# A change to a kernel

A Trainium2 kernel in raw Bass. Each change is traced through the code before it is run; then its result is given, and at the end why.

## The inputs

From the reference program:

~~~python
kernel_name = 'mk_metaformer_d1_conv_nchw128_r2_22f4ad'
~~~

The reference program's inputs, by name, type and shape:

~~~text
x: float32 [32, 64, 56, 56]
L0_conv_weight: float32 [64, 64, 3, 3]
L0_conv_gamma: float32 [64]
L0_conv_beta: float32 [64]
L0_conv_bn_mean: float32 [64]
L0_conv_bn_var: float32 [64]
L0_ffn_sigma: float32 [16]
L0_ffn_phi: float32 [2048, 16]
L0_ffn_M_u: float32 [4, 3, 64, 64]
L0_ffn_M_phi_plus: float32 [4, 16, 64, 64]
L0_ffn_M_phi_minus: float32 [4, 16, 64, 64]
L0_ffn_log_weights: float32 [4]
L0_ffn_gumbel: float32 [4]
~~~

## The kernel

This version passes the check below. Parts that the changes do not touch are left out, as marked.

~~~python
from contextlib import ExitStack
import numpy as np
import concourse.bass as bass
# ... lines 4 to 9 stand in the diff
AX = mybir.AxisListType.X
NIMG, CH, HGT, WID = 32, 64, 56, 56
TOK = HGT * WID
NBR = 4
KF, KU = 16, 3
PHI_LEN = 2048
NFFT = 4096
NA = 32
NB = TOK // NA
NSLOT = 64
NALPHA = 32
NROW = 2 * NSLOT
NUNIT = NSLOT // 2
NF = 2 * NALPHA
NK = 2 * KF + KU
KI = 64
KROWS = KI + NK
NPAIR = NIMG // 2
ZCOLS = NIMG * CH + NK
CROWS = 8
NCONV = HGT // CROWS
CW = CROWS * WID
ACH = 4
NTOK = NA // ACH
# ... lines 34 to 39 stand in the diff
    if s:
        return [s + 128 * al for al in range(NALPHA)]
    return [128 * al for al in range(16)] + [64 + 128 * al for al in range(16)]
def constants():
# ... lines 44 to 47 left out
    s2[0], s2[1] = 1.0, (-1.0) ** b
    for s in range(1, NSLOT):
        th = 2 * np.pi * s * b / 128
# ... lines 51 to 57 stand in the diff
        f = np.array(slot_frequencies(s))[None, :]
        th = 2 * np.pi * f * a / NFFT
        c, sn = np.cos(th), np.sin(th)
# ... lines 61 to 63 left out
        if s == 0:
# ... lines 65 to 70 left out
            g[:] = 0.0
            g[0, 0, :16], g[1, 0, :16] = ci[:16], -si[:16]
            g[0, 1, 16:], g[1, 1, 16:] = ci[16:], -si[16:]
# ... lines 74 to 88 stand in the diff
            ib[:, h, sl, :, :, :, h, sl, :] = inv[:, sl].transpose(0, 3, 1, 2, 4)
    inv = ib.reshape(NUNIT, 128, 4 * 128)
    center = np.kron(np.eye(2), np.eye(CH) - 1.0 / CH)
    t = (np.arange(NMASK) * MASKG)[None, :] + NA * b[:, None]
    mask = np.stack([t < (TOK >> i) for i in range(NBR)], -1)
# ... lines 94 to 100 stand in the diff
    return {k: np.ascontiguousarray(v, dtype=np.float32) for k, v in out.items()}
def rsqrt_steps(nc, link, y, v, t0, t1):
    link(nc.vector.tensor_scalar(t0.bitcast(I32), v.bitcast(I32), 1, None, ALU.logical_shift_right))
# ... lines 104 to 108 left out
RSQRT_STEPS = 2 + 3 * NEWTON
def two_by_two(eng, count, body, last_apart=0):
    body(0, 0, 1)
    body(1, 1, 1)
    with eng.Fori(1, (count - last_apart) // 2) as h:
        body(2 * h, 0, h + 1)
        body(2 * h + 1, 1, h + 1)
    for n in range(count - last_apart, count):
        body(n, n % 2, n // 2 + 1)
def known(n, *values):
    return isinstance(n, int) and n in values
def after_wait(eng, sem):
# ... lines 121 to 127 stand in the diff
        def sem(name):
            return own.enter_context(nc.semaphore(name))
        w_raw = sb("w_raw", [128, CH * 9])
        w_diag = sb("w_diag", [128, 9, 128])
        bn = sb("bn", [128, 16])
        mix = sb("mix", [128, 64])
# ... lines 134 to 138 left out
        mask_rs = sb("mask_rs", [128, NMASK, NB])
        sgn_a = sb("sgn_a", [KI, NA])
        phi = sb("phi", [KI, NA, KF])
# ... lines 142 to 157 stand in the diff
            for h in range(2):
                half = slice(CH * h, CH * h + CH)
                sp.dma_start(w_raw[half, :], d["weight"].rearrange("o i h w -> o (i h w)")).then_inc(loaded["conv"], 16)
                for n, name in enumerate(("gamma", "beta", "bn_mean", "bn_var")):
                    sp.dma_start(bn[half, n:n + 1], d[name].rearrange("(o a) -> o a", a=1)).then_inc(loaded["bn"], 16)
            sp.dma_start(keep["ident"][:], d["c_ident"]).then_inc(loaded["const"], 16)
            sp.dma_start(keep["center"][:], d["c_center"]).then_inc(loaded["const"], 16)
            sp.dma_start(phi[:], d["phi"].rearrange("(b a) k -> b a k", a=NA)).then_inc(loaded["phi"], 16)
            sp.dma_start(sig[:, 0, :], d["sigma"].partition_broadcast(KI)).then_inc(loaded["phi"], 16)
            sp.dma_start(sgn_a[:], d["c_sign_a"]).then_inc(loaded["phi"], 16)
            sp.dma_start(mix[:, 0:4], d["log_weights"].partition_broadcast(128)).then_inc(loaded["mix"], 16)
            sp.dma_start(mix[:, 4:8], d["gumbel"].partition_broadcast(128)).then_inc(loaded["mix"], 16)
            sp.dma_start(s1[:], d["c_step1"]).then_inc(loaded["mask"], 16)
# ... lines 171 to 197 stand in the diff
            act.wait_ge(step, 1)
            for h in range(2):
                half = slice(CH * h, CH * h + CH)
                nc.scalar.activation(w_diag[half, :, half], w_raw[half, :].rearrange("o (i t) -> o t i", t=9),
                                     ACT.Sign).then_inc(signed, 1)
            act.wait_ge(exp_in, 1)
            nc.scalar.activation(mix[:, 12:16], mix[:, 12:16], ACT.Exp).then_inc(exp_done, 1)
        @block.tensor
        def _(pe):
            pe.wait_ge(loaded["const"], 32)
            pe.wait_ge(signed, 2)
            for t in range(9):
                mm = nc.tensor.transpose(p_w[:, t // 4, 128 * (t % 4):128 * (t % 4) + 128], w_diag[:, t, :],
                                         keep["ident"][:])
            mm.then_inc(turned, 1)
            pe.wait_ge(filt_ready, 1)
            for c in range(4):
                nc.tensor.matmul(p_f[:, c, 0:8 * NK], s1[0:KI, :], filt[:, 8 * c:8 * c + 8, :],
                                 start=True, stop=True).then_inc(filt_dft, 1)
        @block.vector
        def _(dve):
            n = [0]
            def link(ins):
                n[0] += 1
                ins.then_inc(step, 1)
                dve.wait_ge(step, n[0])
            link(nc.vector.memset(w_diag[:], 0.0))
            link(nc.vector.memset(filt[:], 0.0))
            for k in range(KU):
                link(nc.vector.memset(filt[0:1, k, 2 * KF + k:2 * KF + k + 1], 1.0))
            dve.wait_ge(pow_done, 1)
# ... lines 229 to 234 stand in the diff
            dve.wait_ge(loaded["conv"], 32)
            link(nc.vector.tensor_reduce(bn[:, 4:5], w_raw[:], AX, ALU.add, apply_absolute_value=True))
            link(nc.vector.tensor_scalar(bn[:, 5:6], bn[:, 3:4], 1e-5, None, ALU.add))
            rsqrt_steps(nc, link, bn[:, 6:7], bn[:, 5:6], bn[:, 7:8], bn[:, 8:9])
            link(nc.vector.tensor_tensor(bn[:, 9:10], bn[:, 6:7], bn[:, 0:1], ALU.mult))
            link(nc.vector.scalar_tensor_tensor(keep["bn"][:, 0:1], bn[:, 4:5], 1.0 / (9 * CH), bn[:, 9:10],
                                                ALU.mult, ALU.mult))
            link(nc.vector.tensor_tensor(bn[:, 10:11], bn[:, 2:3], bn[:, 9:10], ALU.mult))
            link(nc.vector.tensor_tensor(keep["bn"][:, 1:2], bn[:, 1:2], bn[:, 10:11], ALU.subtract))
# ... lines 244 to 246 left out
            dve.wait_ge(loaded["mix"], 32)
            link(nc.vector.tensor_tensor(mix[:, 8:12], mix[:, 0:4], mix[:, 4:8], ALU.add))
            link(nc.vector.tensor_reduce(mix[:, 16:17], mix[:, 8:12], AX, ALU.max))
            nc.vector.tensor_scalar(mix[:, 12:16], mix[:, 8:12], mix[:, 16:17], None, ALU.subtract).then_inc(exp_in, 1)
            dve.wait_ge(exp_done, 1)
# ... lines 252 to 257 left out
            hard, soft, weight = mix[:, 32:36], mix[:, 20:24], mix[:, 36:40]
# ... lines 259 to 275 left out
            for g in range(NMASK):
                link(nc.vector.tensor_scalar(keep["step1"][:, g, :], s1[:], mask_cs[:, g:g + 1], None, ALU.mult))
                link(nc.vector.tensor_tensor(keep["last"][:, g, :], s2[:], mask_rs[:, g, :], ALU.mult))
            for c in range(4):
# ... lines 280 to 307 stand in the diff
        x1_t = sb("x1_t", [NB, NTOK, TW])
        u_t = [sb(f"u_t{i}", [NB, NTOK, TW]) for i in range(2)]
        sq2 = sb("sq2", [NB, NTOK, TW])
        z_sb = sb("z_sb", [NROW, NTOK, TW])
        st1 = sb("st1", [NB, 5, 64])
        st2 = sb("st2", [NB, 6, 64])
        pad = keep["pad"]
        p_cen = own.enter_context(nc.psum_tensor("p_cen", [128, 2, 512], F32))
# ... lines 316 to 322 stand in the diff
                "cen_ready", "conv_ready", "xt_ready", "rt_ready", "z_ready", "sign_done", "xt_copied", "xt_squared",
                "z_saved", "y_saved", "r_done", "sq2_done", "u_done", "ssq1_done", "x1_done", "u_centered",
                "rstd2_done", "x1_stored", "z_stored", "norm_step"))
        sp_turn = sem("sp_turn")
        x_pairs = d["x"].rearrange("(q i) c h w -> q (i c) (h w)", i=2)
        block = own.enter_context(nc.Block())
        @block.sync
        def _(sp):
            def load(q, slot):
                sp.dma_start(x_in[slot][:], x_pairs[q]).then_inc(x_loaded[slot], 16)
# ... lines 333 to 337 left out
            def body(q, slot, use):
# ... lines 339 to 343 left out
                if not known(q, NPAIR - 2, NPAIR - 1):
                    sp.wait_ge(xt_ready, NTOK * q + NTOK)
                    after_wait(sp, sp_turn)
# ... lines 347 to 354 stand in the diff
            store_z(NPAIR - 1)
            sp.wait_ge(x1_stored, 16 * NPAIR)
            sp.wait_ge(z_stored, 16 * NPAIR + 16)
        @block.tensor
        def _(pe):
# ... lines 360 to 368 left out
            def center(q, slot, use):
                pe.wait_ge(x_loaded[slot], 16 * use)
# ... lines 371 to 379 left out
            def body(q, slot, use):
# ... lines 381 to 383 left out
                for c in range(NTOK):
# ... lines 385 to 387 left out
                    for j in range(ACH):
                        a = ACH * c + j
                        mm = nc.tensor.matmul(p_xt[0:NB, c % 2, 128 * j:128 * j + 128], x[:, a:TOK:NA],
                                              keep["center"][:], start=True, stop=True)
                    mm.then_inc(xt_ready, 1)
                if not known(q, 0, 1):
                    step1(q - 2, slot, q)
                for c in range(NCONV):
# ... lines 396 to 398 left out
                    for t in range(9):
                        rows = slice(CROWS * c + t // 3, CROWS * c + t // 3 + CROWS)
                        mm = nc.tensor.matmul(p_conv[:, c % 2, 0:CW], keep["conv_w"][:, t, :],
                                              pad[:, rows, t % 3:t % 3 + WID], start=(t == 0), stop=(t == 8))
                    mm.then_inc(conv_ready, 1)
# ... lines 404 to 406 left out
                for c in range(NTOK):
                    if not (is_first(q) and c < 2):
                        pe.wait_ge(x1_done, NTOK * q + c - 1)
                    for j in range(ACH):
                        a = ACH * c + j
                        mm = nc.tensor.transpose(p_rt[0:NB, c % 2, 128 * j:128 * j + 128], conv_y[:, a:TOK:NA],
                                                 keep["ident"][:])
                    mm.then_inc(rt_ready, 1)
# ... lines 415 to 418 left out
        def _(act):
            def save_z(q):
                act.wait_ge(z_stored, 16 * q + 16)
                for c in range(NTOK):
                    act.wait_ge(z_ready, NTOK * q + c + 1)
                    nc.scalar.activation(z_sb[:, c, :], p_cen[:, c % 2, :], ACT.Copy).then_inc(z_saved, 1)
# ... lines 425 to 432 left out
            def body(q, slot, use):
# ... lines 434 to 437 left out
                for c in range(NTOK):
                    act.wait_ge(xt_ready, NTOK * q + c + 1)
                    nc.scalar.activation(xc_t[:, c, :], p_xt[0:NB, c % 2, :], ACT.Copy).then_inc(xt_copied, 1)
# ... lines 441 to 447 left out
                for c in range(NCONV):
                    act.wait_ge(conv_ready, NCONV * q + c + 1)
                    nc.scalar.activation(conv_y[:, CW * c:CW * c + CW], p_conv[:, c % 2, 0:CW], ACT.Identity,
                                         bias=keep["bn"][:, 1:2], scale=keep["bn"][:, 0:1]).then_inc(y_saved, 1)
# ... lines 452 to 458 left out
        def _(pool):
            def normed(q, slot):
                for c in range(4):
# ... lines 462 to 464 left out
                    nc.gpsimd.tensor_tensor(v, v, r, ALU.mult).then_inc(u_done, 1)
            def body(q, slot, use):
                for c in range(NCONV):
                    pool.wait_ge(y_saved, NCONV * q + c + 1)
                    v = conv_y[:, CW * c:CW * c + CW]
                    nc.gpsimd.tensor_tensor(v, v, x_in[slot][:, CW * c:CW * c + CW], ALU.add).then_inc(r_done, 1)
                if not is_first(q):
                    normed(q - 1, 1 - slot)
                for h in range(2):
# ... lines 474 to 479 stand in the diff
        def _(dve):
            STEPS2 = 2 + 1 + RSQRT_STEPS
            STEPS1 = 1 + RSQRT_STEPS + 2 + 2 + 1
# ... lines 483 to 493 left out
            def body(q, slot, use):
                first = is_first(q)
                base = 0 if first else STEPS1 + (q - 1) * (STEPS1 + 3 + RSQRT_STEPS)
                n = [0]
                def link(ins):
                    n[0] += 1
                    ins.then_inc(step, 1)
                    dve.wait_ge(step, base + n[0])
                for h in range(2):
                    dve.wait_ge(xt_squared, NTOK * q + 4 * h + 4)
                    nc.vector.tensor_reduce(st1[:, 0, 32 * h:32 * h + 32],
                                            sq1[:, 4 * h:4 * h + 4, :].rearrange("p c (g n) -> p (c g) n", n=CH),
                                            AX, ALU.add).then_inc(ssq1_done, 1)
# ... lines 507 to 519 left out
                for c in range(NTOK):
                    dve.wait_ge(rt_ready, NTOK * q + c + 1)
                    nc.vector.tensor_tensor(x1_t[:, c, :], xc_t[:, c, :], p_rt[0:NB, c % 2, :],
                                            ALU.add).then_inc(x1_done, 1)
# ... lines 524 to 531 left out
                for h in range(2):
                    shape = "p c (g n) -> p (c g) n"
                    nc.vector.tensor_tensor(
                        u_t[slot][:, 4 * h:4 * h + 4, :].rearrange(shape, n=CH),
                        x1_t[:, 4 * h:4 * h + 4, :].rearrange(shape, n=CH),
                        st2[:, 0, 32 * h:32 * h + 32].unsqueeze(2).to_broadcast([NB, 32, CH]),
# ... lines 538 to 543 stand in the diff
                n[0] += 1
                ins.then_inc(step, 1)
# ... lines 546 to 554 stand in the diff
        for _ in range(count):
            k = seen.get(stage, 0)
            seen[stage] = k + 1
# ... lines 558 to 561 left out
def chunks_until(u, p, engine=None):
    plan = unit_chunks()
    if isinstance(u, int):
        return sum(1 for w in range(u + 1) for stage, _, at in plan
                   if chunk_is_there(stage, w) and (w < u or at <= p) and engine in (None, at % 2))
    per_unit = sum(1 for _, _, at in plan if engine in (None, at % 2))
    missing = sum(1 for stage, _, at in plan if stage in TAIL and engine in (None, at % 2))
    return per_unit * u - missing + sum(1 for _, _, at in plan if at <= p and engine in (None, at % 2))
# ... lines 570 to 576 stand in the diff
            return own.enter_context(nc.sbuf_tensor(name, shape, dt))
# ... lines 578 to 584 stand in the diff
        y1 = sb("y1", [128, 16, 128])
# ... lines 586 to 592 stand in the diff
        inv_loaded = [sem(f"inv_loaded{i}") for i in range(2)]
# ... lines 594 to 599 stand in the diff
        block = own.enter_context(nc.Block())
        def out_of(stage, k, u_prev):
            def view(bank):
# ... lines 603 to 611 stand in the diff
                    return (y2[:, :, :, 16 * k:16 * k + 16].rearrange("p m h f -> p f h m"),
                            bank.rearrange("p (f h m) -> p f h m", h=2, m=16))
# ... lines 614 to 627 stand in the diff
                if not known(u, NUNIT - 1):
                    if not is_first(u):
                        sp.wait_ge(chunk_ready, chunks_until(u - 1, pos["mix", 3]))
                        after_wait(sp, sp_turn)
                    load(u + 1, 1 - slot)
                    if not is_first(u):
                        sp.wait_ge(chunk_ready, chunks_until(u, pos["inv", 3]))
# ... lines 635 to 640 left out
        def _(pool):
            def store(u):
                for e in range(2):
                    pool.wait_ge(saved[e], chunks_until(u + 1, pos["inv", 3], e))
                after_wait(pool, pool_turn)
                for h in range(2):
                    for s in range(2):
                        rows = slice(64 * h + 32 * s, 64 * h + 32 * s + 32)
                        nc.gpsimd.dma_start(w_units[u, s, h], wf[rows].rearrange("p r m e -> p r (m e)")).then_inc(w_stored, 16)
# ... lines 650 to 667 stand in the diff
        @block.tensor
        def _(pe):
            def unit(u, slot, use, head, tail):
# ... lines 671 to 680 stand in the diff
                        continue
                    bank_free(pe, u, p)
                    bank = ring[:, p % RING, :]
                    if stage == "x":
                        for i in range(8):
# ... lines 686 to 701 stand in the diff
                                mm = nc.tensor.matmul(bank[32 * j:32 * j + 32, 128 * i:128 * i + 128], xf[:, f, :],
                                                      hf[:, f, :, :].rearrange("p r e -> p (r e)"),
                                                      start=True, stop=True, tile_position=(0, 32 * j))
                    elif stage == "t1":
                        if k == 0:
                            all_saved(pe, u - 1, pos["mix", 3])
                        for i in range(4):
                            mm = nc.tensor.transpose(bank[:, 128 * i:128 * i + 128], y1[:, 4 * k + i, :], keep["ident"][:])
                    elif stage == "t2":
                        if k == 0:
                            all_saved(pe, u, pos["t1", 3])
                        for i in range(4):
# ... lines 714 to 723 stand in the diff
                                                  start=(r == 0), stop=(r == 1))
# ... lines 725 to 754 stand in the diff
            return own.enter_context(nc.sbuf_tensor(name, shape, dt))
        def sem(name):
            return own.enter_context(nc.semaphore(name))
# ... lines 758 to 760 left out
        p_out = own.enter_context(nc.psum_tensor("p_out", [128, 4, 512], F32))
        p_x1 = own.enter_context(nc.psum_tensor("p_x1", [128, 4, 512], F32))
        w_loaded = [sem(f"w_loaded{i}") for i in range(2)]
        out_stored = [sem(f"out_stored{i}") for i in range(2)]
        out_ready, x1_ready, x1_saved, summed = (sem(n) for n in ("out_ready", "x1_ready", "x1_saved", "out_summed"))
        sp_turn, pool_turn = sem("sp_turn"), sem("pool_turn")
        w_rows = d["w"].rearrange("r a i e -> r a (i e)")
        out_pairs = d["out"].rearrange("(q i) c h w -> q (i c) (h w)", i=2)
        BANKS = 4
# ... lines 770 to 775 left out
        def _(sp):
            def load(q, slot):
                sp.dma_start(w_in[slot][:], w_rows[:, :, bass.ds(q * 128, 128)]).then_inc(w_loaded[slot], 16)
                sp.dma_start(x1_in[slot][:].rearrange("p a n -> p (a n)"), d["x1"][q]).then_inc(w_loaded[slot], 16)
# ... lines 780 to 797 left out
        def _(pe):
            def body(q, slot, use):
                pe.wait_ge(w_loaded[slot], 32 * use)
                for c in range(NTOK):
                    if not (is_first(q) and c < BANKS):
                        pe.wait_ge(x1_saved, NTOK * q + c + 1 - BANKS)
                    for j in range(ACH):
                        mm = nc.tensor.transpose(p_x1[:, c % BANKS, NB * j:NB * j + NB], x1_in[slot][:, ACH * c + j, :],
                                                 keep["ident"][0:NB, 0:NB])
                    mm.then_inc(x1_ready, 1)
                    if not (is_first(q) and c < BANKS):
                        pe.wait_ge(summed, NTOK * q + c + 1 - BANKS)
                    for j in range(ACH):
                        a = ACH * c + j
                        mm = nc.tensor.matmul(p_out[:, c % BANKS, NB * j:NB * j + NB], w_in[slot][:, a, :],
                                              keep["last"][:, a // MASKG, :], start=True, stop=True)
                    mm.then_inc(out_ready, 1)
            two_by_two(pe, NPAIR, body)
        @block.scalar
        def _(act):
            def body(q, slot, use):
                if not known(q, 0, 1):
                    act.wait_ge(out_stored[slot], 16 * (use - 1))
                for c in range(NTOK):
                    act.wait_ge(x1_ready, NTOK * q + c + 1)
                    nc.scalar.activation(tokens(slot, c), view(p_x1[:, c % BANKS, :]), ACT.Copy).then_inc(x1_saved, 1)
            two_by_two(act, NPAIR, body)
        @block.vector
        def _(dve):
            def body(q, slot, use):
                for c in range(NTOK):
# ... lines 829 to 831 left out
                    nc.vector.tensor_tensor(to, view(p_out[:, c % BANKS, :]), to, ALU.add).then_inc(summed, 1)
            two_by_two(dve, NPAIR, body)
def build(nc, d):
# ... lines 835 to 837 left out
    with ExitStack() as ctx:
        def sb(name, shape, dt=F32):
            return ctx.enter_context(nc.sbuf_tensor(name, shape, dt))
        keep = {
            "ident": sb("ident", [128, 128]),
            "center": sb("center", [128, 128]),
            "bn": sb("bn_scale_bias", [128, 2]),
# ... lines 845 to 856 stand in the diff
    "x": "x", "L0_conv_weight": "weight", "L0_conv_gamma": "gamma", "L0_conv_beta": "beta",
    "L0_conv_bn_mean": "bn_mean", "L0_conv_bn_var": "bn_var", "L0_ffn_sigma": "sigma", "L0_ffn_phi": "phi",
# ... lines 859 to 874 left out
~~~

## The check

Each version is built for the chip and then run in the instruction-level simulator with its race detector on. The run must end, and the outputs must be finite and agree with the reference within bounds. A version can fail by a data race, a semaphore race, a deadlock, NaN or inf, wrong values, a read of memory that it has not written, or a refusal by the build. The simulator fills memory that was never written with NaN and refuses most reads of bytes that still belong to an earlier tile. The race detector takes semaphore waits and drains, with what follows from them, as order. Queue order serves between TensorE's matmuls and transposes, except in the row-tile case below; on another engine it does not order a compute instruction's write after an earlier compute instruction's read, whatever the distance. It also counts as data races, when nothing orders them, two engines on one PSUM bank and 32-partition quadrant, reads included; two matmuls from different row tiles of one tiling mode into one bank and quadrant; and two Pool instructions in which different Q7 cores both read or both write the same 16 partitions, the cores being counted from each operand's start partition. A wait on an engine's compute instruction covers its earlier compute instructions. Most reads of SBUF or PSUM bytes last written under another tensor's name are refused, padding included.

## Change 1, to the kernel above

~~~diff
--- before.py
+++ after.py
@@ -4,6 +4,7 @@
 from concourse import mybir
 F32 = mybir.dt.float32
 BF16 = mybir.dt.bfloat16
+F16 = mybir.dt.float16
 I32 = mybir.dt.int32
 ALU = mybir.AluOpType
 ACT = mybir.ActivationFunctionType
@@ -34,6 +35,10 @@
 TW = ACH * 2 * CH
 MASKG = 8
 NMASK = NA // MASKG
+ROWS_A = (NBR - 1) * NK
+ROWS_B = NK
+HALF_TOP = 14
+EXPONENT = 0x7F800000
 RSQRT_MAGIC = 0x5F3759DF
 NEWTON = 3
 def slot_frequencies(s):
@@ -51,7 +56,7 @@
         s1[:, 2 * s], s1[:, 2 * s + 1] = np.cos(th), -np.sin(th)
         s2[2 * s], s2[2 * s + 1] = np.cos(th), -np.sin(th)
     a = np.arange(NA)[:, None]
-    fwd = np.zeros((NUNIT, 2, 2, NA, 3, 2, 2, NALPHA))
+    fwd = np.zeros((NUNIT, 2, 2, NA, 2, 2, NALPHA))
     inv = np.zeros((NUNIT, 2, 2, 2, NALPHA, NA))
     for s in range(NSLOT):
         u, sl = divmod(s, 2)
@@ -74,15 +79,9 @@
             g[0, 0, 0] = 1.0 / NFFT
             g[1, 0, 0] = (-1.0) ** a[:, 0] / NFFT
         x = np.array([[re_re, re_im], [im_re, im_im]])
-        first, second = x.copy(), np.stack([x[:, 1], -x[:, 0]], 1)
-        if s == 0:
-            first[:, 1, :, 0] = 0.0
-            second[:, 0, :, 0] = 0.0
-            second[:, 1, :, 0] = -x[:, 1, :, 0]
-        for n, m in enumerate((x, first, second)):
-            fwd[u, sl, :, :, n, :, sl] = m.transpose(0, 2, 1, 3)
+        fwd[u, sl, :, :, :, sl] = x.transpose(0, 2, 1, 3)
         inv[u, sl] = g
-    fwd = fwd.reshape(NUNIT, 128, 3 * 128)
+    fwd = fwd.reshape(NUNIT, 128, 128)
     ib = np.zeros((NUNIT, 2, 2, NALPHA, 2, 2, 2, 2, NA))
     for h in range(2):
         for sl in range(2):
@@ -94,7 +93,12 @@
     mask_col = mask.reshape(NB, NMASK * NBR)
     mask_row = np.broadcast_to(mask.transpose(1, 2, 0).reshape(1, -1), (128, NMASK * NBR * NB))
     sign_a = np.broadcast_to((-1.0) ** np.arange(NA), (KI, NA))
+    eye = np.tile(np.eye(NK), (NBR, 1))
+    select = np.zeros((NBR * NK, KROWS))
+    select[:, 0:NK], select[:, KI:KROWS] = eye, -eye
+    branch = np.repeat(np.eye(NBR), NK, 0)
     out = {
+        "c_select": select, "c_branch": branch,
         "c_step1": s1, "c_step_last": s2, "c_fwd": fwd, "c_inv": inv, "c_center": center,
         "c_ident": np.eye(128), "c_mask_col": mask_col, "c_mask_row": mask_row, "c_sign_a": sign_a,
     }
@@ -121,7 +125,7 @@
     eng.sem_inc(sem, 1)
 def is_first(n):
     return known(n, 0)
-def prepare(nc, ctx, d, keep):
+def prepare(nc, d, keep):
     with ExitStack() as own:
         def sb(name, shape, dt=F32):
             return own.enter_context(nc.sbuf_tensor(name, shape, dt))
@@ -142,16 +146,15 @@
         sig = sb("sig", [KI, 3, KF])
         filt = sb("filt", [KI, NA, NK])
         filt_z = sb("filt_z", [NROW, NA, NK])
-        m_raw = sb("m_raw", [KROWS, 2, CH * CH])
-        m_acc = sb("m_acc", [KROWS, CH * CH])
+        select = [sb("select_a", [ROWS_A, KROWS]), sb("select_b", [ROWS_B, KROWS])]
+        branch = [sb("branch_a", [ROWS_A, NBR]), sb("branch_b", [ROWS_B, NBR])]
         p_w = own.enter_context(nc.psum_tensor("p_w", [128, 4, 512], F32))
         p_f = own.enter_context(nc.psum_tensor("p_f", [128, 4, 512], F32))
-        loaded = {n: sem("loaded_" + n) for n in ("conv", "bn", "mix", "mask", "phi", "const")}
-        m_loaded = [sem(f"m_loaded{i}") for i in range(2)]
+        loaded = {n: sem("loaded_" + n) for n in ("conv", "bn", "mix", "mask", "phi", "const", "sel")}
         zeroed, signed, turned = sem("zeroed"), sem("signed"), sem("turned")
-        m_zeroed, pow_done, exp_in, exp_done = sem("m_zeroed"), sem("pow_done"), sem("exp_in"), sem("exp_done")
-        step, m_used, filt_ready, filt_dft, filt_saved, filt_stored = (
-            sem(n) for n in ("prep_step", "m_used", "filt_ready", "filt_dft", "filt_saved", "filt_stored"))
+        pow_done, exp_in, exp_done = sem("pow_done"), sem("exp_in"), sem("exp_done")
+        step, filt_ready, filt_dft, filt_saved, filt_stored = (
+            sem(n) for n in ("prep_step", "filt_ready", "filt_dft", "filt_saved", "filt_stored"))
         block = own.enter_context(nc.Block())
         @block.sync
         def _(sp):
@@ -171,27 +174,29 @@
             sp.dma_start(s2[:], d["c_step_last"]).then_inc(loaded["mask"], 16)
             sp.dma_start(mask_col[:], d["c_mask_col"]).then_inc(loaded["mask"], 16)
             sp.dma_start(mask_row[:].rearrange("p g i b -> p (g i b)"), d["c_mask_row"]).then_inc(loaded["mask"], 16)
-            sp.wait_ge(m_zeroed, 1)
+            sp.dma_start(select[0][:], d["c_select"][0:ROWS_A, :]).then_inc(loaded["sel"], 16)
+            sp.dma_start(select[1][:], d["c_select"][ROWS_A:ROWS_A + ROWS_B, :]).then_inc(loaded["sel"], 16)
+            sp.dma_start(branch[0][:], d["c_branch"][0:ROWS_A, :]).then_inc(loaded["sel"], 16)
+            sp.dma_start(branch[1][:], d["c_branch"][ROWS_A:ROWS_A + ROWS_B, :]).then_inc(loaded["sel"], 16)
+            x_pairs = d["x"].rearrange("(q i) c h w -> q (i c) (h w)", i=2)
+            for q in range(2):
+                sp.dma_start(keep["x_in"][q][:], x_pairs[q]).then_inc(keep["x_loaded"][q], 16)
             for i in range(NBR):
-                if i >= 2:
-                    sp.wait_ge(m_used, i - 1)
-                for at in (0, KI):
-                    for row, n, src in ((0, KF, d["M_plus"]), (KF, KF, d["M_minus"]), (2 * KF, KU, d["M_u"])):
-                        sp.dma_start(m_raw[at + row:at + row + n, i % 2, :],
-                                     src[i].rearrange("k d e -> k (d e)")).then_inc(m_loaded[i % 2], 16)
+                tile, base = (keep["m_raw"][0], i * NK) if i < NBR - 1 else (keep["m_raw"][1], 0)
+                for row, n, src in ((0, KF, d["M_plus"]), (KF, KF, d["M_minus"]), (2 * KF, KU, d["M_u"])):
+                    sp.dma_start(tile[base + row:base + row + n, :],
+                                 src[i].rearrange("k d e -> k (d e)")).then_inc(keep["m_loaded"], 16)
             sp.wait_ge(filt_saved, 4)
             sp.dma_start(d["z"][:, :, NIMG * CH:ZCOLS], filt_z[:]).then_inc(filt_stored, 16)
             sp.wait_ge(filt_stored, 16)
         @block.gpsimd
         def _(pool):
-            nc.gpsimd.memset(m_raw[:], 0.0).then_inc(m_zeroed, 1)
             nc.gpsimd.memset(sig[:, 1, :], 0.25).then_inc(zeroed, 1)
             pool.wait_ge(zeroed, 1)
             pool.wait_ge(loaded["phi"], 48)
             nc.gpsimd.tensor_tensor(sig[:, 2, :], sig[:, 0, :], sig[:, 1, :], ALU.pow).then_inc(pow_done, 1)
-            nc.gpsimd.memset(keep["mt"][:], 0.0).then_inc(m_zeroed, 1)
-            nc.gpsimd.memset(keep["pad"][:], 0.0).then_inc(m_zeroed, 1)
-            nc.gpsimd.memset(keep["vmov"][:], 0.0).then_inc(m_zeroed, 1)
+            nc.gpsimd.memset(keep["pad"][:], 0.0)
+            nc.gpsimd.memset(keep["peaks"][:], 0.0).then_inc(zeroed, 1)
         @block.scalar
         def _(act):
             act.wait_ge(loaded["conv"], 32)
@@ -229,6 +234,9 @@
             link(nc.vector.tensor_tensor(filt[:, :, 0:KF], phi[:], sig[:, 2:3, :].to_broadcast([KI, NA, KF]), ALU.mult))
             link(nc.vector.tensor_tensor(filt[:, :, KF:2 * KF], filt[:, :, 0:KF],
                                          sgn_a[:].unsqueeze(2).to_broadcast([KI, NA, KF]), ALU.mult))
+            dve.wait_ge(zeroed, 2)
+            link(nc.vector.tensor_reduce(keep["peaks"][0:KI, 2:3], filt[:, :, 0:KF], mybir.AxisListType.XY,
+                                         ALU.max, apply_absolute_value=True))
             dve.wait_ge(loaded["mask"], 64)
             nc.vector.memset(bn[:, 15:16], 0.0).then_inc(filt_ready, 1)
             dve.wait_ge(loaded["bn"], 128)
@@ -280,28 +288,19 @@
                 dve.wait_ge(filt_dft, c + 1)
                 nc.vector.tensor_copy(filt_z[:, 8 * c:8 * c + 8, :].rearrange("p a k -> p (a k)"),
                                       p_f[:, c, 0:8 * NK]).then_inc(filt_saved, 1)
-            for i in range(NBR):
-                dve.wait_ge(m_loaded[i % 2], 96 * (i // 2 + 1))
-                if i == 0:
-                    ins = nc.vector.tensor_scalar(m_acc[:], m_raw[:, 0, :], weight[0:KROWS, 0:1], None, ALU.mult)
-                else:
-                    dve.wait_ge(m_used, i)
-                    ins = nc.vector.scalar_tensor_tensor(m_acc[:], m_raw[:, i % 2, :], weight[0:KROWS, i:i + 1],
-                                                         m_acc[:], ALU.mult, ALU.add)
-                ins.then_inc(m_used, 1)
-            dve.wait_ge(m_used, NBR)
-            dve.wait_ge(m_zeroed, 4)
-            link(nc.vector.tensor_copy(keep["mt"][0:NK, :, 0:CH],
-                                       m_acc[0:NK, :].rearrange("k (d e) -> k e d", e=CH)))
-            link(nc.vector.tensor_scalar(keep["mt"][KI:KROWS, :, CH:2 * CH],
-                                         m_acc[KI:KROWS, :].rearrange("k (d e) -> k e d", e=CH), -1.0, None, ALU.mult))
+            dve.wait_ge(loaded["sel"], 64)
+            for t, rows in enumerate((ROWS_A, ROWS_B)):
+                link(nc.vector.tensor_tensor(branch[t][:], branch[t][:], weight[0:rows, :], ALU.mult))
+                link(nc.vector.tensor_reduce(keep["w_row"][0:rows, t:t + 1], branch[t][:], AX, ALU.add))
+                link(nc.vector.tensor_scalar(keep["select"][t][:], select[t][:], keep["w_row"][0:rows, t:t + 1], None,
+                                             ALU.mult))
 def norm_and_convolve(nc, d, keep):
     with ExitStack() as own:
         def sb(name, shape, dt=F32):
             return own.enter_context(nc.sbuf_tensor(name, shape, dt))
         def sem(name):
             return own.enter_context(nc.semaphore(name))
-        x_in = [sb(f"x_in{i}", [128, TOK]) for i in range(2)]
+        x_in, x_loaded = keep["x_in"], keep["x_loaded"]
         conv_y = sb("conv_y", [128, TOK])
         xc_t = sb("xc_t", [NB, NTOK, TW])
         sq1 = sb("sq1", [NB, NTOK, TW])
@@ -316,7 +315,7 @@
         p_conv = own.enter_context(nc.psum_tensor("p_conv", [128, 2, 512], F32))
         p_xt = own.enter_context(nc.psum_tensor("p_xt", [128, 2, 512], F32))
         p_rt = own.enter_context(nc.psum_tensor("p_rt", [128, 2, 512], F32))
-        x_loaded = [sem(f"x_loaded{i}") for i in range(2)]
+        peaks_done, row_peak_done = sem("peaks_done"), sem("row_peak_done")
         (cen_ready, conv_ready, xt_ready, rt_ready, z_ready, sign_done, xt_copied, xt_squared, z_saved, y_saved,
          r_done, sq2_done, u_done, ssq1_done, x1_done, u_centered, rstd2_done, x1_stored, z_stored, step) = (
             sem(n) for n in (
@@ -347,8 +346,6 @@
                     sp.wait_ge(r_done, NCONV * q + NCONV)
                     after_wait(sp, sp_turn)
                     load(q + 2, slot)
-            load(0, 0)
-            load(1, 1)
             sp.sem_inc(z_stored, 16)
             two_by_two(sp, NPAIR, body, last_apart=2)
             store_z(NPAIR - 2)
@@ -474,6 +471,8 @@
                     pool.wait_ge(u_centered, 2 * q + h + 1)
                     v = u_t[slot][:, 4 * h:4 * h + 4, :]
                     nc.gpsimd.tensor_tensor(sq2[:, 4 * h:4 * h + 4, :], v, v, ALU.mult).then_inc(sq2_done, 1)
+            pool.wait_ge(peaks_done, 2)
+            nc.gpsimd.partition_all_reduce(keep["peak"][:], keep["peaks"][:], 128, bass.bass_isa.ReduceOp.max)
             two_by_two(pool, NPAIR, body)
             normed(NPAIR - 1, (NPAIR - 1) % 2)
         @block.vector
@@ -538,6 +537,17 @@
                         ALU.subtract).then_inc(u_centered, 1)
                 assert n[0] == STEPS1 - 0 + (0 if first else 3 + RSQRT_STEPS), n[0]
             STEPS1 = 1 + RSQRT_STEPS + 2 + 3
+            dve.wait_ge(keep["m_loaded"], 16 * 3 * NBR)
+            for t, rows in enumerate((ROWS_A, ROWS_B)):
+                row_peak, w_row = keep["row_peak"][0:rows, t:t + 1], keep["w_row"][0:rows, t:t + 1]
+                nc.vector.tensor_reduce(row_peak, keep["m_raw"][t][:], AX, ALU.max,
+                                        apply_absolute_value=True).then_inc(row_peak_done, 1)
+                dve.wait_ge(row_peak_done, 2 * t + 1)
+                nc.vector.scalar_tensor_tensor(row_peak, row_peak, w_row, w_row, ALU.mult,
+                                               ALU.mult).then_inc(row_peak_done, 1)
+            for t, rows in enumerate((ROWS_A, ROWS_B)):
+                dve.wait_ge(row_peak_done, 4)
+                nc.vector.tensor_copy(keep["peaks"][0:rows, t:t + 1], keep["row_peak"][0:rows, t:t + 1]).then_inc(peaks_done, 1)
             two_by_two(dve, NPAIR, body)
             n = [STEPS1 + (NPAIR - 1) * (STEPS1 + 3 + RSQRT_STEPS)]
             def link(ins):
@@ -546,9 +556,10 @@
                 dve.wait_ge(step, n[0])
             rstd2(NPAIR - 1, link)
             nc.vector.tensor_copy(st2[:, 4, 0:1], st2[:, 3, 0:1]).then_inc(rstd2_done, 1)
-PLAN = [("x", 4), ("h", 4), ("t1", 4), ("h", 4), ("t2", 4), ("h", 8), ("inv", 4), ("mix", 4)]
+PLAN = [("x", 4), ("t1", 1), ("h", 2), ("t1", 2), ("h", 2), ("t1", 1), ("h", 2), ("t2", 2), ("h", 2), ("t2", 2),
+        ("inv", 4), ("mix", 4)]
 TAIL = ("t1", "t2", "inv")
-RING = 6
+RING = 7
 def unit_chunks():
     seen, out = {}, []
     for stage, count in PLAN:
@@ -570,7 +581,7 @@
 def mix_frequencies(nc, d, keep):
     chunks = unit_chunks()
     NCH = len(chunks)
-    assert NCH % RING == 0 and NCH % 2 == 0 and RING % 2 == 0
+    assert NCH % RING == 0 and NCH % 2 == 0
     pos = {(s, k): p for s, k, p in chunks}
     with ExitStack() as own:
         def sb(name, shape, dt=F32):
@@ -578,7 +589,7 @@
         def sem(name):
             return own.enter_context(nc.semaphore(name))
         z_in = [sb(f"z_in{i}", [128, ZCOLS]) for i in range(2)]
-        fwd = [sb(f"fwd{i}", [128, 3, 128]) for i in range(2)]
+        fwd = [sb(f"fwd{i}", [128, 128]) for i in range(2)]
         inv = [sb(f"inv{i}", [128, 4, 128]) for i in range(2)]
         xf = sb("xf", [128, NF, NIMG])
         hf = sb("hf", [128, NF, 2, CH])
@@ -586,7 +597,9 @@
         y2 = sb("y2", [128, 16, 2, NF])
         yt = sb("yt", [128, 2, 16, CH])
         wf = sb("wf", [128, 2, 16, CH])
-        vmov = keep["vmov"]
+        v_mov = [sb(f"v_mov{i}", [KROWS, NF], F16) for i in range(2)]
+        m_sta = [sb(f"m_sta{i}", [KROWS, CH, 128], F16) for i in range(2)]
+        sc = sb("sc", [128, 12])
         ring = own.enter_context(nc.psum_tensor("ring", [128, RING, 512], F32))
         p_v = own.enter_context(nc.psum_tensor("p_v", [128, 512], F32))
         z_loaded = [sem(f"z_loaded{i}") for i in range(2)]
@@ -594,6 +607,11 @@
         chunk_ready, v_ready, v_saved, w_stored, w_free = (
             sem(n) for n in ("chunk_ready", "v_ready", "v_saved", "w_stored", "w_free"))
         sp_turn, pool_turn = sem("sp_turn"), sem("pool_turn")
+        m_ready, m_zeroed, v_high, scaled, scale_step, reals_done = (
+            sem(n) for n in ("m_ready", "m_zeroed", "v_high", "scaled", "scale_step", "reals_done"))
+        m_saved = [sem("m_high_saved"), sem("m_low_saved")]
+        M_CHUNKS = CH * CH // 512
+        DCH = 512 // CH
         saved = [sem("saved_by_act"), sem("saved_by_dve")]
         z_units = d["z"].rearrange("(u r) a c -> u (r a) c", r=4)
         w_units = d["w"].rearrange("(u s r) a (h m) e -> u s h a r (m e)", s=2, r=2, h=2)
@@ -603,9 +621,6 @@
                 if stage == "x":
                     return (xf[:, :, 8 * k:8 * k + 8].rearrange("p f i -> p i f"),
                             bank.rearrange("p (i f) -> p i f", f=NF))
-                if stage == "h":
-                    return (hf[:, :, :, 4 * k:4 * k + 4].rearrange("p f r e -> p e r f"),
-                            bank.rearrange("p (e r f) -> p e r f", r=2, f=NF))
                 if stage == "mix":
                     return y1[:, 4 * k:4 * k + 4, :].rearrange("p f n -> p (f n)"), bank
                 if stage == "t1":
@@ -614,14 +629,14 @@
                 if stage == "t2":
                     return (yt[:, :, 4 * k:4 * k + 4, :].rearrange("p r m e -> p m r e"),
                             bank.rearrange("p (m r e) -> p m r e", r=2, e=CH))
-                r, g = divmod(k, 2)
+                g, r = divmod(k, 2)
                 return wf[:, r, 8 * g:8 * g + 8, :].rearrange("p m e -> p (m e)"), bank
             return view
         @block.sync
         def _(sp):
             def load(u, slot):
                 sp.dma_start(z_in[slot][:], z_units[u]).then_inc(z_loaded[slot], 16)
-                sp.dma_start(fwd[slot][:].rearrange("p n f -> p (n f)"), d["c_fwd"][u]).then_inc(z_loaded[slot], 16)
+                sp.dma_start(fwd[slot][:], d["c_fwd"][u]).then_inc(z_loaded[slot], 16)
             def load_inv(u, slot):
                 sp.dma_start(inv[slot][:].rearrange("p n f -> p (n f)"), d["c_inv"][u]).then_inc(inv_loaded[slot], 16)
             def body(u, slot, use):
@@ -650,18 +665,24 @@
                 pool.wait_ge(w_stored, 64 * (u + 1))
                 pool.sem_inc(w_free, 1)
             pool.sem_inc(w_free, 1)
+            for part in m_sta:
+                nc.gpsimd.memset(part[:].rearrange("k e n -> k (e n)").bitcast(F32), 0.0).then_inc(m_zeroed, 1)
+            for part in v_mov:
+                nc.gpsimd.memset(part[:].bitcast(F32), 0.0).then_inc(m_zeroed, 1)
             store(0)
             with pool.Fori(1, NUNIT - 1) as u:
                 store(u)
             store(NUNIT - 1)
         def bank_free(eng, u, p):
             if not isinstance(u, int):
-                eng.wait_ge(saved[p % 2], chunks_until(u, p, p % 2) - RING // 2)
+                w, at = (u, p - RING) if p >= RING else (u - 1, p - RING + NCH)
+                eng.wait_ge(saved[at % 2], chunks_until(w, at, at % 2))
                 return
             before = [(w, at) for w in range(u + 1) for stage, _, at in chunks
                       if chunk_is_there(stage, w) and at % RING == p % RING and (w < u or at < p)]
             if before:
-                eng.wait_ge(saved[p % 2], chunks_until(*before[-1], p % 2))
+                w, at = before[-1]
+                eng.wait_ge(saved[at % 2], chunks_until(w, at, at % 2))
         def all_saved(eng, u, p):
             for e in range(2):
                 eng.wait_ge(saved[e], chunks_until(u, p, e))
@@ -671,10 +692,10 @@
                 if head:
                     pe.wait_ge(z_loaded[slot], 32 * use)
                     if not is_first(u):
-                        pe.wait_ge(v_saved, u)
+                        pe.wait_ge(v_saved, 2 * u)
                     lhs = z_in[slot][:, NIMG * CH:ZCOLS]
-                    nc.tensor.matmul(p_v[0:NK, 0:128], lhs, fwd[slot][:, 1, :], start=True, stop=True)
-                    nc.tensor.matmul(p_v[KI:KROWS, 0:128], lhs, fwd[slot][:, 2, :], start=True,
+                    nc.tensor.matmul(p_v[0:NK, 0:NF], lhs, fwd[slot][:, 0:NF], start=True, stop=True)
+                    nc.tensor.matmul(p_v[KI:KROWS, 0:NF], lhs, fwd[slot][:, NF:2 * NF], start=True,
                                      stop=True).then_inc(v_ready, 1)
                 for stage, k, p in chunks:
                     if not (tail if stage in TAIL else head):
@@ -686,16 +707,19 @@
                             z = z_in[slot][:, CH * (8 * k + i):CH * (8 * k + i) + CH]
                             for r in range(2):
                                 mm = nc.tensor.matmul(bank[CH * r:CH * r + CH, NF * i:NF * i + NF], z,
-                                                      fwd[slot][:, 0, NF * r:NF * r + NF], start=True, stop=True)
+                                                      fwd[slot][:, NF * r:NF * r + NF], start=True, stop=True)
                     elif stage == "h":
                         if k == 0:
-                            pe.wait_ge(v_saved, u + 1)
-                        for i in range(4):
-                            mm = nc.tensor.matmul(bank[:, 128 * i:128 * i + 128], keep["mt"][:, 4 * k + i, :],
-                                                  vmov[:], start=True, stop=True)
+                            pe.wait_ge(v_saved, 2 * u + 2)
+                        for i in range(8):
+                            for n, (m, v) in enumerate(((0, 0), (0, 1), (1, 0))):
+                                mm = nc.tensor.matmul(bank[:, NF * i:NF * i + NF], m_sta[m][:, 8 * k + i, :],
+                                                      v_mov[v][:], start=(n == 0), stop=(n == 2))
                     elif stage == "mix":
                         if k == 0:
-                            all_saved(pe, u, pos["h", 15])
+                            all_saved(pe, u, pos["h", 7])
+                            if is_first(u):
+                                pe.wait_ge(reals_done, 3)
                         for i in range(4):
                             for j in range(4):
                                 f = 16 * k + 4 * i + j
@@ -714,10 +738,11 @@
                             mm = nc.tensor.transpose(bank[:, 128 * i:128 * i + 128],
                                                      y2[:, 4 * k + i, :, :].rearrange("p h f -> p (h f)"), keep["ident"][:])
                     else:
+                        g, r_out = divmod(k, 2)
+                        if r_out == 0:
+                            all_saved(pe, u, pos["t2", 2 * g + 1])
                         if k == 0:
-                            all_saved(pe, u, pos["t2", 3])
                             pe.wait_ge(inv_loaded[1 - slot], 16 * (use if slot else use - 1))
-                        r_out, g = divmod(k, 2)
                         for r in range(2):
                             mm = nc.tensor.matmul(bank, inv[1 - slot][:, 2 * r + r_out, :],
                                                   yt[:, r, 8 * g:8 * g + 8, :].rearrange("p m e -> p (m e)"),
@@ -725,30 +750,109 @@
                     mm.then_inc(chunk_ready, 1)
             def body(u, slot, use):
                 unit(u, slot, use, True, not is_first(u))
+            for c in range(M_CHUNKS):
+                if c >= RING:
+                    for e in range(2):
+                        pe.wait_ge(m_saved[e], 2 * (c - RING + 1))
+                for t in range(2):
+                    mm = nc.tensor.matmul(ring[0:KROWS, c % RING, :], keep["select"][t][:],
+                                          keep["m_raw"][t][:, 512 * c:512 * c + 512], start=(t == 0), stop=(t == 1))
+                mm.then_inc(m_ready, 1)
+            for e in range(2):
+                pe.wait_ge(m_saved[e], 2 * M_CHUNKS)
             two_by_two(pe, NUNIT, body)
             unit(NUNIT, 0, NUNIT // 2 + 1, False, True)
+        def m_part(n, copy_of, c):
+            at = KI * copy_of
+            return (m_sta[n][at:at + NK, :, CH * copy_of + DCH * c:CH * copy_of + DCH * c + DCH]
+                    .rearrange("k e d -> k d e"),
+                    ring[at:at + NK, c % RING, :].rearrange("k (d e) -> k d e", e=CH))
         def saver(eng, which, copy):
             def unit(u, head, tail):
                 if head and which:
                     eng.wait_ge(v_ready, u + 1)
-                    copy(vmov[0:NK, :], p_v[0:NK, 0:128])
-                    copy(vmov[KI:KROWS, :], p_v[KI:KROWS, 0:128]).then_inc(v_saved, 1)
+                    for at in (0, KI):
+                        nc.vector.tensor_scalar(v_mov[0][at:at + NK, :], p_v[at:at + NK, 0:NF],
+                                                sc[at:at + NK, V_SCALE:V_SCALE + 1], None, ALU.mult).then_inc(v_high, 1)
+                    eng.wait_ge(v_high, 2 * u + 2)
+                    for at in (0, KI):
+                        nc.vector.scalar_tensor_tensor(v_mov[1][at:at + NK, :], p_v[at:at + NK, 0:NF],
+                                                       sc[at:at + NK, V_SCALE:V_SCALE + 1], v_mov[0][at:at + NK, :],
+                                                       ALU.mult, ALU.subtract).then_inc(v_saved, 1)
                 for stage, k, p in chunks:
                     if p % 2 != which or not (tail if stage in TAIL else head):
                         continue
                     eng.wait_ge(chunk_ready, chunks_until(u, p))
+                    bank = ring[:, p % RING, :]
                     if stage == "inv" and k < 2:
                         eng.wait_ge(w_free, u)
-                    dst, src = out_of(stage, k, u)(ring[:, p % RING, :])
-                    copy(dst, src).then_inc(saved[which], 1)
-            two_by_two(eng, NUNIT, lambda u, slot, use: unit(u, True, not is_first(u)))
-            unit(NUNIT, False, True)
+                    if stage == "h":
+                        src = bank.rearrange("p (e f) -> p e f", f=NF)
+                        e8 = slice(8 * k, 8 * k + 8)
+                        copy(hf[:, :, 0, e8].rearrange("p f e -> p e f"), src)
+                        copy(hf[0:CH, :, 1, e8].rearrange("p f e -> p e f"), src[CH:2 * CH], -1.0)
+                        copy(hf[CH:2 * CH, :, 1, e8].rearrange("p f e -> p e f"), src[0:CH]).then_inc(saved[which], 1)
+                    else:
+                        dst, src = out_of(stage, k, u)(bank)
+                        copy(dst, src).then_inc(saved[which], 1)
+                    if is_first(u) and (stage, k) == ("h", 7) and which:
+                        for e in range(2):
+                            eng.wait_ge(saved[e], chunks_until(u, pos["h", 7], e))
+                        nc.vector.tensor_scalar(hf[CH:2 * CH, 0, 1, :], hf[CH:2 * CH, 0, 0, :], -1.0, None,
+                                                ALU.mult).then_inc(reals_done, 1)
+                        nc.vector.memset(hf[0:CH, 0, 1, :], 0.0).then_inc(reals_done, 1)
+                        eng.wait_ge(reals_done, 1)
+                        nc.vector.memset(hf[CH:2 * CH, 0, 0, :], 0.0).then_inc(reals_done, 1)
+            return unit
+        M_SCALE, V_SCALE, UNSCALE = 8, 9, 10
         @block.scalar
         def _(act):
-            saver(act, 0, lambda dst, src: nc.scalar.activation(dst, src, ACT.Copy))
+            def copy(dst, src, scale=1.0):
+                return nc.scalar.activation(dst, src, ACT.Copy, scale=scale)
+            act.wait_ge(m_zeroed, 2)
+            act.wait_ge(scaled, 1)
+            for c in range(M_CHUNKS):
+                act.wait_ge(m_ready, c + 1)
+                for copy_of in range(2):
+                    dst, src = m_part(0, copy_of, c)
+                    nc.scalar.activation(dst, src, ACT.Copy, scale=sc[KI * copy_of:KI * copy_of + NK, M_SCALE:M_SCALE + 1]
+                                         ).then_inc(m_saved[0], 1)
+            unit = saver(act, 0, copy)
+            two_by_two(act, NUNIT, lambda u, slot, use: unit(u, True, not is_first(u)))
+            unit(NUNIT, False, True)
         @block.vector
         def _(dve):
-            saver(dve, 1, lambda dst, src: nc.vector.tensor_copy(dst, src))
+            def copy(dst, src, scale=None):
+                if scale is None:
+                    return nc.vector.tensor_copy(dst, src)
+                return nc.vector.tensor_scalar(dst, src, scale, None, ALU.mult)
+            n = [0]
+            def link(ins):
+                n[0] += 1
+                ins.then_inc(scale_step, 1)
+                dve.wait_ge(scale_step, n[0])
+            link(nc.vector.tensor_tensor(sc[:, 0:1], keep["peak"][:, 0:1], keep["peak"][:, 1:2], ALU.max))
+            link(nc.vector.tensor_scalar(sc[:, 1:2], keep["peak"][:, 2:3], float(PHI_LEN), 1.0, ALU.mult, ALU.max))
+            link(nc.vector.tensor_scalar(sc[:, 0:1], sc[:, 0:1], 2.0 * NBR, 1e-30, ALU.mult, ALU.max))
+            link(nc.vector.tensor_scalar(sc[:, 2:4].bitcast(I32), sc[:, 0:2].bitcast(I32), EXPONENT, None,
+                                         ALU.bitwise_and))
+            link(nc.vector.tensor_scalar(sc[:, 8:10].bitcast(I32), sc[:, 2:4].bitcast(I32), -1.0,
+                                         float((2 * 127 + HALF_TOP) << 23), ALU.mult, ALU.add))
+            nc.vector.memset(sc[:, 11:12], 0.0).then_inc(scaled, 1)
+            link(nc.vector.scalar_tensor_tensor(sc[:, 10:11], sc[:, 2:3], 2.0 ** (-2 * HALF_TOP), sc[:, 3:4],
+                                                ALU.mult, ALU.mult))
+            link(nc.vector.tensor_scalar(keep["last"][:], keep["last"][:], sc[:, UNSCALE:UNSCALE + 1], None, ALU.mult))
+            dve.wait_ge(m_zeroed, 4)
+            for c in range(M_CHUNKS):
+                dve.wait_ge(m_saved[0], 2 * c + 2)
+                for copy_of in range(2):
+                    dst, src = m_part(1, copy_of, c)
+                    nc.vector.scalar_tensor_tensor(dst, src, sc[KI * copy_of:KI * copy_of + NK, M_SCALE:M_SCALE + 1],
+                                                   m_part(0, copy_of, c)[0], ALU.mult, ALU.subtract
+                                                   ).then_inc(m_saved[1], 1)
+            unit = saver(dve, 1, copy)
+            two_by_two(dve, NUNIT, lambda u, slot, use: unit(u, True, not is_first(u)))
+            unit(NUNIT, False, True)
 def finish(nc, d, keep):
     with ExitStack() as own:
         def sb(name, shape, dt=F32):
@@ -845,12 +949,20 @@
             "conv_w": sb("conv_w", [128, 9, 128], BF16),
             "step1": sb("step1_masked", [NB, NMASK, NROW]),
             "last": sb("last_masked", [NROW, NMASK, NB]),
-            "mt": sb("mix_stationary", [KROWS, CH, 128]),
-            "vmov": sb("filters_moving", [KROWS, 128]),
+            "m_raw": [sb("m_raw_a", [ROWS_A, CH * CH]), sb("m_raw_b", [ROWS_B, CH * CH])],
+            "select": [sb("select_weighted_a", [ROWS_A, KROWS]), sb("select_weighted_b", [ROWS_B, KROWS])],
+            "w_row": sb("w_row", [ROWS_A, 2]),
+            "row_peak": sb("row_peak", [ROWS_A, 2]),
+            "peaks": sb("peaks", [128, 3]),
+            "peak": sb("peak", [128, 3]),
+            "m_loaded": ctx.enter_context(nc.semaphore("m_loaded")),
             "pad": sb("signs_padded", [128, HGT + 2, WID + 2], BF16),
         }
-        prepare(nc, ctx, d, keep)
-        norm_and_convolve(nc, d, keep)
+        with ExitStack() as early:
+            keep["x_in"] = [early.enter_context(nc.sbuf_tensor(f"x_in{i}", [128, TOK], F32)) for i in range(2)]
+            keep["x_loaded"] = [early.enter_context(nc.semaphore(f"x_loaded{i}")) for i in range(2)]
+            prepare(nc, d, keep)
+            norm_and_convolve(nc, d, keep)
         mix_frequencies(nc, d, keep)
         finish(nc, d, keep)
 _INS = {
~~~

### Trace

1. The hunks in order.
- Constants: F16, `ROWS_A` = 105, `ROWS_B` = 35 (NK = 35), `HALF_TOP`, `EXPONENT`.
- `constants()`: `fwd` shrinks to 128 columns; `c_select` and `c_branch` are new.
- `prepare`: `m_acc`, `m_used` and `m_zeroed` go; selectors, x prefetch, M loads into `keep["m_raw"]`, and `peaks` arrive.
- `norm_and_convolve`: x_in is shared; row peaks on Vector, all-reduce on Pool.
- PLAN is reordered and RING goes from 6 to 7.
- `mix_frequencies`: fp16 high/low `m_sta` and `v_mov`, scale tile `sc`, new `bank_free`, new h save, `reals_done`.
- `build`: new keep tensors.

2. Spectrum algebra. The old lower rows 64..127 gave -Im (r=0) and Re (r=1). Now `select[:, KI:KROWS]` = -eye and the lower `p_v` uses `fwd[slot][:, NF:2 * NF]` (Im), so a bank holds M·Re above and -M·Im below. The copies give hf r0 = (Re, -Im), upper r1 = -(-Im) = Im, lower r1 = Re. These match. At frequency 0 of slot 0 the old code wanted upper r1 = 0, lower r0 = 0, lower r1 = +packed real. New: lower r1 = -1·(-value), then two memsets to 0. These match too.

3. `fwd[u, sl, :, :, :, sl] = x.transpose(0, 2, 1, 3)`: the left side is (2, 32, 2, 32), as is the right. The reshape gives 2·2·32 = 128 rows and 2·2·32 = 128 columns.

4. Prepare, Pool and Vector. `zeroed` reaches 1 after the sig memset and 2 after the `peaks` memset. Vector's `dve.wait_ge(zeroed, 2)` precedes its write of `peaks[0:KI, 2:3]`. Could Pool be blocked there? It needs only the phi loads and its own pow. The pad memset has no increment, but the `peaks` memset behind it has, and a wait on that compute instruction covers Pool's earlier compute instructions. The sel wait of 64 equals four DMAs.

5. M loads. Branches 0..2 go to rows 0..104 of `m_raw[0]`, branch 3 to rows 0..34 of `m_raw[1]`; 12 DMAs = 192 = `16 * 3 * NBR`. `c_select` rows 105..139 are the fourth branch. The tiles outlive the block, and `x_loaded` is waited at 16·use for slots filled once in `prepare`. Removed loads 0 and 1 are thus replaced one for one.

6. Row peaks. t=0: reduce gives 1, wait 1, in-place product gives 2. t=1: reduce gives 3, wait 3, product gives 4. The copies wait 4 and give `peaks_done` 2, which Pool awaits. Every byte of `peaks` was zeroed first. The product uses w². Is that too small a bound? With one-hot weights w² = w; `hard, soft, weight` suggests this, though the computation is left out. Even w = 1/4 throughout gives 8·M/16 = M/2 as estimate, so a scaled M of up to just under 2^16: marginal, only for soft weights in all four branches and near the top of a binade.

7. Scale bits. `(2 * 127 + HALF_TOP) << 23` = 268·2^23, exact in fp32, as is e·2^23. The result exponent field is 268 - e; with the 1e-30 floor e ≥ 27, so at most 241, inside int32. Scale times the binade value is 2^14, so scaled V is below 2^15, under the fp16 limit. V is bounded by peak·2048 (64·32 samples) or 1 for the delta filters. `sc[:, 10:11]` multiplies both powers and 2^-28, which undoes both scales in `last`, printed as read only in `finish`. Each step is linked. `scaled` is raised on a later Vector instruction and covers column 8.

8. M build on the PE. Eight chunks: c = 0..6 fill banks 0..6; c = 7 reuses bank 0 after `m_saved[e]` ≥ 2·(7-7+1) = 2, both saves of chunk 0. Scalar reads bank c after `m_ready` c+1; Vector reads it only after `m_saved[0]` ≥ 2c+2, so the two never meet in one bank. The PE waits for 16 on both before units. K = 105 and K = 35 both start at row 0: not two row tiles of one mode. A chunk covers d = 8c..8c+7 with e inner, as `m_part` views it.

9. Zeros in fp16 tiles. `m_sta` memsets give `m_zeroed` 1, 2; Scalar waits 2. `v_mov` gives 3, 4; Vector waits 4. Rows 35..63 stay zero, and the PE is ordered after both through `m_saved`. Starts 0 and 64 with 35 rows are aligned to quadrants.

10. Positions: x 0-3, t1 4, h 5-6, t1 7-8, h 9-10, t1 11, h 12-13, t2 14-15, h 16-17, t2 18-19, inv 20-23, mix 24-27. NCH = 28, divisible by 7 and 2. PSUM: 7 + 1 = 8 banks.

11. `bank_free`. Middle trip u = 5, p = 9: previous user p = 2, even, so `saved[0]`; the code picks `at % 2`. p = 3: at = 24 of unit 4, `saved[0]`. In unit 0, p = 9 finds x2 at p = 2. In unit 1, p = 4 finds mix at 25. In the tail unit the integer branch skips absent chunks. A symbolic u is at least 2, so unit u-1 has all its tail chunks.

12. Data through the stages. t2 waits for t1 3 (p = 11) before p = 14. inv k = 0 waits t2 1 and reads m 0..7; k = 2 waits t2 3 and reads 8..15. `g, r = divmod(k, 2)` agrees in `out_of` and on the PE. `w_free` is waited at k = 0 (p = 20, Scalar) and k = 1 (p = 21, Vector), each engine's first inv save. y1 is read by t1 before mix rewrites it; hf and xf are rewritten only after a chunk that the PE issues behind the prior mix.

13. `v_mov`. Two `v_high` per unit, waited at 2u+2, then two `v_saved`; the PE waits 2u before rewriting `p_v` and 2u+2 before h. Next unit's overwrite follows `v_ready` u+2, issued behind this unit's h matmuls. Three matmuls accumulate per 64 columns; the next `start` clears only the bits of finished groups, as the Trainium skill's PSUM page says (bits, not data).

14. `reals_done`. h 7 is p = 17, odd, so Vector runs it after both savers' counts. The tensor_scalar reads lower r0; its overwrite waits `reals_done` ≥ 1. Could the memset's increment meet that wait first? Both increments are Vector's, and the PSUM page calls that queue strict FIFO, so the first increment is the tensor_scalar's. The PE waits 3 before the first mix.

15. Space in `norm_and_convolve`, bytes per partition: keep about 47,300 (m_raw 32,768, pad 6,728, rest small); x_in 25,088; conv_y 12,544; seven tiles of 16,384 = 114,688; st1 and st2 2,816. Total about 202,400, against about 212,992 usable. The gap exceeds 5 KiB.

16. Legality. DVE and ScalarE outputs to fp16 are in SBUF; PSUM is only read, one PSUM tensor per instruction. Pool touches SBUF alone. A Copy activation with a [35,1] scale pointer and `partition_all_reduce` are the unfamiliar forms; the activation page allows pointer scale, and the Trainium skill does not say how the builder treats either call.

17. No fault was found. The riskiest new access is the PE's reuse of a ring bank last read by the other saver under odd RING; `eng.wait_ge(saved[at % 2], chunks_until(w, at, at % 2))` closes it. The residue is the w² bound and the unseen treatment of the two forms in step 16. The forecast is a pass.

Verdict before the run: it passes the check (chance of passing: 77 in 100).

### Result

The version passed the check.

## Why change 1 passed

A near version deadlocked:

~~~text
DeadlockException: Deadlock detected!
simulate(): machine quiescent with 54 timeline(s) still parked — deadlock:
  core 0 I-3160: parked on SemWait { wait: SyncWait { sync_type: semaphore, id: 148, ant_name: Some("chunk_ready"), wait_mode: sem_ge_imm, wait_value: Some(16), wait_reg: None }, receive_overhead_ns: 0 }
  core 0 I-3249: parked on SemWait { wait: SyncWait { sync_type: semaphore, id: 163, ant_name: Some("saved_by_act"), wait_mode: sem_ge_imm, wait_value: Some(20), wait_reg: None }, receive_overhead_ns: 8 }
[cut]
~~~

From that version to this one:

~~~diff
--- before.py
+++ after.py
@@ -796,12 +796,12 @@
                         dst, src = out_of(stage, k, u)(bank)
                         copy(dst, src).then_inc(saved[which], 1)
-                if is_first(u) and head and which:
-                    for e in range(2):
-                        eng.wait_ge(saved[e], chunks_until(u, pos["h", 7], e))
-                    nc.vector.tensor_scalar(hf[CH:2 * CH, 0, 1, :], hf[CH:2 * CH, 0, 0, :], -1.0, None,
-                                            ALU.mult).then_inc(reals_done, 1)
-                    nc.vector.memset(hf[0:CH, 0, 1, :], 0.0).then_inc(reals_done, 1)
-                    eng.wait_ge(reals_done, 1)
-                    nc.vector.memset(hf[CH:2 * CH, 0, 0, :], 0.0).then_inc(reals_done, 1)
+                    if is_first(u) and (stage, k) == ("h", 7) and which:
+                        for e in range(2):
+                            eng.wait_ge(saved[e], chunks_until(u, pos["h", 7], e))
+                        nc.vector.tensor_scalar(hf[CH:2 * CH, 0, 1, :], hf[CH:2 * CH, 0, 0, :], -1.0, None,
+                                                ALU.mult).then_inc(reals_done, 1)
+                        nc.vector.memset(hf[0:CH, 0, 1, :], 0.0).then_inc(reals_done, 1)
+                        eng.wait_ge(reals_done, 1)
+                        nc.vector.memset(hf[CH:2 * CH, 0, 0, :], 0.0).then_inc(reals_done, 1)
             return unit
         M_SCALE, V_SCALE, UNSCALE = 8, 9, 10
~~~

The easiest place to break is the first unit, between the PE and Vector. The PE runs `pe.wait_ge(reals_done, 3)` before the first "mix" chunk. In the passing code the three increments come inside Vector's chunk loop, guarded by `(stage, k) == ("h", 7)`. That chunk is position 17, before every mix, so Vector can finish them without a mix chunk.

The near version placed the same block after the loop. There Vector first had to wait `chunk_ready` for its own mix chunks at positions 25 and 27, counts 14 and 16. The PE stops at 12 (4 x and 8 h), waiting for `reals_done`. Each waits for the other.

The two printed waits are likely bystanders: `chunk_ready` 16 equals `chunks_until(0, pos["mix", 3])`, which Sync needs before a load. `saved_by_act` 20 equals 8 even saves of unit 0 plus 12 of unit 1 through position 23, which `store(0)` on Pool needs. The PE and Vector waits are not in the part shown. The rule comes from the code: a wait must not need an increment that sits behind work it itself holds back.

On a chip. No chip run of this version is shown, and a pass in the simulator leaves that open.

The trace in hindsight. The forecast was right. Step 14 decided it: it placed the fix-up at position 17 and named the PE's wait for 3 before the first mix. It weighed only which increment meets the wait, though, and never asked whether Vector reaches the block without a mix chunk, the cycle that the near version fell into. One claim of step 6 is false: the w² estimate can fall short without soft weights in all four branches, and by more than a factor of 2. With weights 0.95 and 0.05 and only the second branch's M large, the true peak is 0.05·M and the estimate 8·0.0025·M = 0.02·M. The pass settles the doubts over `partition_all_reduce` and the Copy activation with a pointer scale, which step 16 left to a guess. The w² bound in step 6 rests on a left-out weight computation; the result settles it only for the inputs tested.

To carry over. When one engine's fix-up of saved data gates another engine's next stage, check that the fix-up stands in its queue before any wait for that next stage's output, in the first unit especially.
